# A change to a kernel

A Trainium2 kernel in raw Bass. Each change is traced through the code before it is run; then its result is given, and at the end why.

## The inputs

From the reference program:

~~~python
kernel_name = 'mk_adj_preln_d2_adj_r2_410171'
_drawn_inputs = setup_inputs
def setup_inputs(seed: int=0):
    np.random.seed(seed)
    _w = jnp.asarray
    def _rec_inputs():
        import jax
        import jax.numpy as jnp
        _gk = jax.random.key(seed)
        x = -0.0003929 + 0.9999 * jax.random.normal(jax.random.fold_in(_gk, 1), (8, 1024, 256), jnp.float32)
        _a = jax.random.bernoulli(jax.random.fold_in(_gk, 2), 0.00195312, (8, 1024, 1024))
        _a = jnp.logical_or(_a, jnp.swapaxes(_a, -1, -2))
        _a = jnp.logical_or(_a, jnp.eye(1024, dtype=bool))
        _af = _a.astype(jnp.float32)
        _af = _af * jax.random.uniform(jax.random.fold_in(_gk, 3), (8, 1024, 1024), jnp.float32, 0.05, 1)
        adj = _af
        return (x, adj)
    x, adj = _rec_inputs()
    def _L0_gnn_setup():
        import jax, jax.numpy as jnp
        import numpy as np
        B, N, C_IN, C_OUT = (8, 2048, 256, 256)
        key = jax.random.key(seed)
        k1, k2, k3, k4 = jax.random.split(key, 4)
        node_features = jax.random.normal(k1, (B, N, C_IN), dtype=jnp.float32)
        adj_matrix = jax.random.uniform(k2, (B, N, N), dtype=jnp.float32)
        W = jax.random.normal(k3, (C_IN, C_OUT), dtype=jnp.float32) / np.sqrt(C_IN)
        b = jax.random.normal(k4, (C_OUT,), dtype=jnp.float32) * 0.01
        return {'node_features': node_features, 'adj_matrix': adj_matrix, 'W': W, 'b': b}
    _L0_gnn_all = _L0_gnn_setup()
    _L0_gnn_in = {k: v for k, v in _L0_gnn_all.items() if k in ('W', 'b')}
    del _L0_gnn_all
    def _L1_gnn_setup():
        import jax, jax.numpy as jnp
        import numpy as np
        B, N, D = (8, 1024, 256)
        key = jax.random.key(seed)
        ks = jax.random.split(key, 8)
        scale = 0.5 / np.sqrt(D)
        x = jax.random.normal(ks[0], (B, N, D), dtype=jnp.float32)
        adj = jax.random.uniform(ks[1], (B, N, N), dtype=jnp.float32)
        Wq_w = jax.random.normal(ks[2], (D, D), dtype=jnp.float32) * scale
        Wk_w = jax.random.normal(ks[3], (D, D), dtype=jnp.float32) * scale
        Wv_w = jax.random.normal(ks[4], (D, D), dtype=jnp.float32) * scale
        Wq_b = jnp.zeros((D,), dtype=jnp.float32)
        Wk_b = jnp.zeros((D,), dtype=jnp.float32)
        Wv_b = jnp.zeros((D,), dtype=jnp.float32)
        return {'x': x, 'adj': adj, 'Wq_w': Wq_w, 'Wq_b': Wq_b, 'Wk_w': Wk_w, 'Wk_b': Wk_b, 'Wv_w': Wv_w, 'Wv_b': Wv_b}
    _L1_gnn_all = _L1_gnn_setup()
    _L1_gnn_in = {k: v for k, v in _L1_gnn_all.items() if k in ('Wq_w', 'Wq_b', 'Wk_w', 'Wk_b', 'Wv_w', 'Wv_b')}
    del _L1_gnn_all
    return {'x': x, 'adj': adj, 'L0_gnn_W': _L0_gnn_in['W'], 'L0_gnn_b': _L0_gnn_in['b'], 'L1_gnn_Wq_w': _L1_gnn_in['Wq_w'], 'L1_gnn_Wq_b': _L1_gnn_in['Wq_b'], 'L1_gnn_Wk_w': _L1_gnn_in['Wk_w'], 'L1_gnn_Wk_b': _L1_gnn_in['Wk_b'], 'L1_gnn_Wv_w': _L1_gnn_in['Wv_w'], 'L1_gnn_Wv_b': _L1_gnn_in['Wv_b']}
def setup_inputs(seed=0):
    import zlib
    import numpy as np
    out = dict(_drawn_inputs(seed))
    spreads = {'L1_gnn_Wq_b': (0.0, 0.1), 'L1_gnn_Wk_b': (0.0, 0.8), 'L1_gnn_Wv_b': (0.0, 0.1)}
    factors = {'L0_gnn_b': 6.888}
    for name, (base, spread) in spreads.items():
        noise = np.random.default_rng([zlib.crc32(name.encode()), seed]).standard_normal(out[name].shape)
        drawn = base * np.exp(spread * noise) if base else spread * noise
        out[name] = jnp.asarray(drawn.astype(out[name].dtype))
    for name, factor in factors.items():
        out[name] = (out[name] * factor).astype(out[name].dtype)
    return out
~~~

## The kernel

This version passes the check below. Parts that the changes do not touch are left out, as marked.

~~~python
import concourse.bass as bass
from concourse import mybir
from contextlib import ExitStack
F32 = mybir.dt.float32
F32R = mybir.dt.float32r
ALU = mybir.AluOpType
ACT = mybir.ActivationFunctionType
AX = mybir.AxisListType
P = 128
EPS = 1e-5
def build(nc, x, adj, w0, b0, wq, bq, wk, bk, wv, bv, out):
    B, N, C = x.shape
    CH = C // P
    Q = 512
    NC = N // Q
    KT = N // P
    QT = Q // P
    TILES = NC * KT
    MH = N // Q
# ... lines 20 to 28 stand in the diff
        def ps(name, shape):
# ... lines 30 to 36 stand in the diff
        x_in = sb("x_in", [P, KT, C])
        xb = sb("xb", [P, KT, C])
        hf = sb("hf", [P, 2, C])
        h0_hi = sb("h0_hi", [P, KT, C], F32R)
# ... lines 41 to 49 stand in the diff
        ht_hi = sb("ht_hi", [P, CH, N], F32R)
        ht_lo = sb("ht_lo", [P, CH, N], F32R)
        z_hi = sb("z_hi", [P, CH, N], F32R)
        z_lo = sb("z_lo", [P, CH, N], F32R)
# ... lines 54 to 60 stand in the diff
        o_sb = sb("o_sb", [P, QT, C])
        st0 = sb("st0", [P, QT, 6])
        mv0 = sb("mv0", [P, NC, QT, 2])
        ve0 = sb("ve0", [P, NC, QT])
        nm0 = sb("nm0", [P, NC, QT])
        rstd0 = sb("rstd0", [P, NC, QT])
        nmr0 = sb("nmr0", [P, NC, QT])
        st1 = sb("st1", [P, 2, 6])
        mv1 = sb("mv1", [P, 2, 2, 2])
        ve1 = sb("ve1", [P, 2, 2])
        nm1 = sb("nm1", [P, 2, 2])
        rstd1 = sb("rstd1", [P, 2, 2])
        nmr1 = sb("nmr1", [P, 2, 2])
        ident = sb("ident", [P, P])
        ones = sb("ones", [P, P])
        mhalf = sb("mhalf", [P, QT])
        w_hi = sb("w_hi", [P, CH, C], F32R)
        w_lo = sb("w_lo", [P, CH, C], F32R)
# ... lines 79 to 92 left out
        bank_t = ps("bank_t", [P, Q])
        bank_s = ps("bank_s", [P, Q])
# ... lines 95 to 100 stand in the diff
        stored = sem("stored")
        ident_zero = sem("ident_zero")
        ident_ready = sem("ident_ready")
        bprod_ready = sem("bprod_ready")
# ... lines 105 to 111 stand in the diff
        z_done = sem("z_done")
        v_done = sem("v_done")
        s_done = sem("s_done")
        pv_done = sem("pv_done")
        a_hi_ready = sem("a_hi_ready")
        a_t_ready = sem("a_t_ready")
        rsum_ready = sem("rsum_ready")
# ... lines 119 to 123 left out
        hf_ready = sem("hf_ready")
        h1_ready = sem("h1_ready")
        half_att_read = sem("half_att_read")
        a_lo_ready = sem("a_lo_ready")
        p_ready = sem("p_ready")
# ... lines 129 to 135 stand in the diff
        v_lo_ready = sem("v_lo_ready")
        gk_ready = sem("gk_ready")
        h0_hi_ready = sem("h0_hi_ready")
        h0_ready = sem("h0_ready")
        x1_ready = sem("x1_ready")
# ... lines 141 to 146 left out
        st1_ready = sem("st1_ready")
        rinv1_ready = sem("rinv1_ready")
# ... lines 149 to 152 left out
        pow1 = sem("pow1")
        ln1_ready = sem("ln1_ready")
        xb_ready = sem("xb_ready")
        x1b_ready = sem("x1b_ready")
        def nth(per, batch, n, by=1):
            value = (batch * per + (n + 1)) * by
            return max(value, 0) if isinstance(value, int) else value
# ... lines 160 to 178 left out
        def norm_steps(i, s, layer1, layer0):
            if s in (1, 2) and layer1:
                return i, 1, s - 1
            if s in (9, 10) and layer0:
                return i + 1, 0, s - 9
            return None
# ... lines 185 to 192 left out
        def end_steps(i, s, layer1, layer0):
            if s in (11, 12) and layer0:
                return "h", i + 1, s - 11
            if s in (13, 14) and layer0:
                return "z", i + 1, s - 13
            if s in (5, 6) and layer1:
                return "v", i, s + 1
            return None
        def h0_steps(i, s, layer1, layer0, after):
# ... lines 202 to 205 left out
            if s in (2, 4) and layer0:
                return [(i + 1, 3 + s // 2)]
# ... lines 208 to 229 stand in the diff
                sp.dma_start(b0_all[:, :], b0.rearrange("(a d) -> a d", a=1)
                             .to_broadcast([P, C])).then_inc(biases_in, 16)
                sp.dma_start(bv_all[:, :], bv.rearrange("(a d) -> a d", a=1)
                             .to_broadcast([P, C])).then_inc(biases_in, 16)
                with nc.allow_non_contiguous_dma(reason="two vectors of 256 down the partitions"):
                    sp.dma_start(bqk[:, 0], bq.rearrange("(t p) -> p t", p=P)).then_inc(biases_in, 16)
                    sp.dma_start(bqk[:, 1], bk.rearrange("(t p) -> p t", p=P)).then_inc(biases_in, 16)
# ... lines 237 to 264 stand in the diff
                                   ALU.add).then_inc(xb_ready, 1)
            def rstd_x(a, c):
                pool.wait_ge(st0_ready, nth(NC, a, c))
                pool.wait_ge(hf_ready, nth(KT, a - 1, QT * c + QT - 1))
                pool.tensor_tensor(rstd0[:, c], ve0[:, c], mhalf[:, 0:QT], ALU.pow).then_inc(pow0, 1)
                pool.wait_ge(pow0, nth(NC, a, c))
                pool.tensor_tensor(nmr0[:, c], nm0[:, c], rstd0[:, c], ALU.mult).then_inc(ln0_ready, 1)
            def setup():
                pool.memset(ident[:, :], 0.0).then_inc(ident_zero, 1)
# ... lines 274 to 283 left out
            def step(i, s, layer1, layer0, after, before):
                b, a = i, i + 1
                c, t = s // KT, s % KT
                if t == 1 and (before if c == 0 else layer1):
                    ob, oc = (b, 0) if c else (b - 1, 1)
                    pool.wait_ge(half_out_ready, nth(NC, ob, oc))
                    pool.wait_ge(half_att_read, nth(NC, ob, oc))
# ... lines 291 to 298 stand in the diff
                    r = QT * c + 2 * pair
                    pool.wait_ge(h1_ready, nth(KT, n, r + 1))
                    pool.tensor_tensor(x1[:, r:r + 2], x1[:, r:r + 2],
                                       bv_all[:, None, :].to_broadcast([P, 2, C]),
                                       ALU.add).then_inc(x1b_ready, 1)
                if s == 3 and layer0:
# ... lines 305 to 319 stand in the diff
            def h0_relu(a, r):
                act.wait_ge(ln0_ready, nth(NC, a, r // QT))
                act.wait_ge(h0_ready, nth(KT, a, r - 2))
# ... lines 323 to 340 stand in the diff
                    act.wait_ge(ht_done, nth(4, n, 2 * cc - 1))
                for k in range(2):
                    r = 2 * pair + k
                    act.activation(h1[:, r], x1[:, QT * cc + r], ACT.Relu,
                                   bias=nmr1[:, pair, k:k + 1],
                                   scale=rstd1[:, pair, k:k + 1]).then_inc(h1_ready, 1)
            def operation_hi(op, bank):
                kind, n, x = op
                cols = slice(Q * (x // 2), Q * (x // 2) + Q)
                if kind == "h":
                    act.wait_ge(ht_done, nth(4, n, x))
                    act.activation(ht_hi[:, x % 2, cols], bank[:, :], ACT.Copy).then_inc(ht_hi_ready, 1)
                elif kind == "z":
                    act.wait_ge(z_done, nth(4, n, x))
                    act.activation(z_hi[:, x % 2, cols], bank[:, :], ACT.Identity,
                                   bias=bz[:, x % 2:x % 2 + 1]).then_inc(z_hi_ready, 1)
                else:
                    act.wait_ge(v_done, nth(KT, n, x))
                    act.activation(v_hi[:, x, 0:C], bank[:, 0:C], ACT.Copy).then_inc(v_hi_ready, 1)
# ... lines 360 to 362 left out
            def step(i, s, layer1, layer0, after, before):
                b, a = i, i + 1
                c, t = s // KT, s % KT
                side = side_steps(i, s, layer1, layer0)
# ... lines 367 to 379 stand in the diff
                if side and s == 5:
                    operation_hi(side, op_bank(side, first))
                if layer1:
                    act.wait_ge(s_done, nth(TILES, b, s))
                    if c == 0:
                        act.wait_ge(gk_ready, nth(KT, b, t))
                    act.activation(score_bank(s, layer0), score_bank(s, layer0), ACT.Exp,
                                   bias=gk[:, t:t + 1]).then_inc(exp_ready, 1)
                if side and s != 5:
                    operation_hi(side, op_bank(side, first))
# ... lines 390 to 414 stand in the diff
                    ins.then_inc(half_att_read, 1)
                for h0 in h0_steps(i, s, layer1, layer0, after):
                    h0_relu(*h0)
                if end:
                    operation_hi(end, op_bank(end, first))
            turns(act, step, setup)
        @block.vector
# ... lines 422 to 434 stand in the diff
            def moments_x(a, c):
                for r in range(QT):
                    dve.bn_aggr(mv0[:, c, r], st0[:, r]).then_inc(mv0_ready, 1)
                dve.wait_ge(ln0_ready, nth(NC, a - 1, c))
# ... lines 439 to 448 stand in the diff
                ins.then_inc(setup_dve, 1)
                dve.wait_ge(setup_dve, links[0])
            def operation_lo(op, bank):
                kind, n, x = op
                cols = slice(Q * (x // 2), Q * (x // 2) + Q)
                if kind == "h":
                    dve.wait_ge(ht_hi_ready, nth(4, n, x))
                    dve.tensor_tensor(ht_lo[:, x % 2, cols], bank[:, :], ht_hi[:, x % 2, cols],
                                      ALU.subtract).then_inc(ht_lo_ready, 1)
                elif kind == "z":
                    dve.wait_ge(z_hi_ready, nth(4, n, x))
                    dve.scalar_tensor_tensor(z_lo[:, x % 2, cols], bank[:, :], bz[:, x % 2:x % 2 + 1],
                                             z_hi[:, x % 2, cols], ALU.add,
                                             ALU.subtract).then_inc(z_lo_ready, 1)
# ... lines 463 to 478 left out
            def first_turn(s):
# ... lines 480 to 489 left out
                if 6 <= s < 6 + 2 * CH:
# ... lines 491 to 495 left out
                    else:
                        link(dve.tensor_copy(wv_hi[:, k, 0:C + 1], att[:, CH + k, 0:C + 1]))
                        dve.tensor_tensor(wv_lo[:, k, 0:C + 1], att[:, CH + k, 0:C + 1],
                                          wv_hi[:, k, 0:C + 1], ALU.subtract)
# ... lines 500 to 503 left out
            def step(i, s, layer1, layer0, after, before):
                b, a = i, i + 1
                c, t = s // KT, s % KT
                side = side_steps(i, s, layer1, layer0)
# ... lines 508 to 516 stand in the diff
                    operation_lo(("z", b, 2), bank_t)
                    operation_lo(("z", b, 3), bank_s)
                    operation_lo(("v", b, 4), bank_t)
                if side and s == 5:
                    operation_lo(side, op_bank(side, first))
# ... lines 522 to 530 stand in the diff
                if s in (8 if first else 7, 11, 13, 14) and after:
                    stats_x(a + 1, {7: 0, 8: 0, 11: 2, 13: 4, 14: 6}[s], 2)
                if norm:
                    n, cc, pair = norm
                    dve.wait_ge(y_done, nth(4, n, 2 * cc + pair))
                    dve.wait_ge(rinv0_ready, nth(NC, n, cc))
                    dve.wait_ge(xb_ready, nth(NC, n, cc))
                    if pair == 0:
                        dve.wait_ge(half_out_ready, nth(NC, n - 1, cc))
                    else:
                        dve.wait_ge(out_ready, nth(NC, n - 1, cc + 1))
                    for k in range(2):
                        r = 2 * pair + k
                        y = (bank_s if first else bank_t)[:, C * k:C * k + C]
                        ins = dve.scalar_tensor_tensor(x1[:, QT * cc + r], y,
# ... lines 546 to 565 stand in the diff
                        dve.wait_ge(g_hi_ready, nth(4, n, 2 * (1 - c) + k))
                        dve.tensor_tensor(g_lo[:, k], agg[:, k], g_hi[:, k],
                                          ALU.subtract).then_inc(g_lo_ready, 1)
                if norm:
                    n, cc, pair = norm
                    for k in range(2):
                        dve.bn_aggr(mv1[:, pair, k], st1[:, k]).then_inc(mv1_ready, 1)
                    dve.wait_ge(mv1_ready, nth(KT, n, QT * cc + 2 * pair + 1))
                    dve.tensor_scalar(ve1[:, pair], mv1[:, pair, :, 1], EPS, None, ALU.add)
                    dve.tensor_scalar(nm1[:, pair], mv1[:, pair, :, 0], -1.0, None,
                                      ALU.mult).then_inc(st1_ready, 1)
                if t == 0 and (before if c == 0 else layer1):
                    ob, oc = (b, 0) if c else (b - 1, 1)
                    dve.wait_ge(pv_done, nth(TILES, ob, (s - 1) % TILES))
                    dve.wait_ge(half_att_read, nth(NC, ob, oc - 1))
                    dve.reciprocal(rinv1[:, :], att[:, :, C]).then_inc(rinv1_ready, 1)
# ... lines 582 to 599 stand in the diff
                    ins.then_inc(half_out_ready, 1)
# ... lines 601 to 604 left out
                if first:
# ... lines 606 to 608 left out
        def _(pe):
# ... lines 610 to 616 left out
            def weight_products():
# ... lines 618 to 634 left out
                for o in range(CH):
                    mm = pe.matmul(att[:, 0, C + CH:C + CH + 1], ones[:, :], bprod[:, o:o + 1],
                                   start=(o == 0), stop=(o == CH - 1))
                mm.then_inc(setup_pe, 1)
            def step(i, s, layer1, layer0, after, before):
                b, a = i, i + 1
# ... lines 641 to 655 stand in the diff
                    elif s > 0:
                        pe.wait_ge(p_ready, nth(TILES, b, s - (1 if layer0 or s < 3 else 2)))
                    elif before:
                        pe.wait_ge(p_ready, nth(TILES, b - 1, TILES - 1))
                    else:
                        pe.wait_ge(x1_ready, nth(4, b, 1))
                        pe.wait_ge(z_lo_ready, nth(4, b, 1))
                    rows_t = slice(P * (s % KT), P * (s % KT) + P)
                    for k in range(CH):
                        mm = three(score_bank(s, layer0),
# ... lines 666 to 668 left out
                    mm.then_inc(s_done, 1)
                def aggregate(n, tile, halves):
# ... lines 671 to 675 left out
                    pe.wait_ge(a_lo_ready, nth(TILES, n, tile))
                    for k in halves:
                        ch = slice(P * k, P * k + P)
                        mm = three(agg[:, k], h0_hi[:, m, ch], h0_lo[:, m, ch],
# ... lines 680 to 702 stand in the diff
                        pe.wait_ge(half_out_ready, nth(NC, n, tile // KT - 1))
                        pe.wait_ge(half_att_read, nth(NC, n, tile // KT - 1))
                        if not before:
                            pe.wait_ge(v_lo_ready, nth(KT, n, 2))
                    pe.wait_ge(v_lo_ready, nth(KT, n, kt))
                    pe.wait_ge(p_lo_ready, nth(TILES, n, tile))
                    for r in row_tiles:
                        q = slice(P * r, P * r + P)
                        mm = three(att[:, r, 0:VW], p_hi[:, tile % 2, q], p_lo[:, tile % 2, q],
                                   v_hi[:, kt], v_lo[:, kt], kt == 0, kt == KT - 1)
                    if r == QT - 1:
# ... lines 714 to 723 stand in the diff
                            mm = three(y_bank[:, C * r:C * r + C], g_hi[:, k, q], g_lo[:, k, q],
                                       w_hi[:, k], w_lo[:, k], k == 0, k == CH - 1)
                    mm.then_inc(y_done, 1)
                def operation(op, bank):
                    kind, n, x = op
                    cols = slice(Q * (x // 2), Q * (x // 2) + Q)
                    if kind == "h":
                        pe.wait_ge(h1_ready, nth(KT, n, QT * (x // 2) + QT - 1))
                        for r in range(QT):
                            mm = pe.transpose(bank[:, P * r:P * r + P],
                                              h1[:, r, P * (x % 2):P * (x % 2) + P], ident[:, :])
                        mm.then_inc(ht_done, 1)
                    elif kind == "z":
                        dd = slice(P * (x % 2), P * (x % 2) + P)
                        for k in range(CH):
                            pe.wait_ge(ht_lo_ready, nth(4, n, 2 * (x // 2) + k))
                            mm = three(bank[:, :], m_hi[:, k, dd], m_lo[:, k, dd],
                                       ht_hi[:, k, cols], ht_lo[:, k, cols], k == 0, k == CH - 1)
                        mm.then_inc(z_done, 1)
                    else:
                        pe.wait_ge(ht_lo_ready, nth(4, n, 2 * (x // QT) + 1))
                        rows_x = slice(P * x, P * x + P)
                        for k in range(CH):
                            mm = three(bank[:, 0:VW], ht_hi[:, k, rows_x], ht_lo[:, k, rows_x],
                                       wv_hi[:, k], wv_lo[:, k], k == 0, k == CH - 1)
                        mm.then_inc(v_done, 1)
# ... lines 750 to 763 stand in the diff
                    values(b, s - 2, range(QT - 1, QT))
                    values(*late, range(QT - 2))
                    operation(("z", b, 2), bank_t)
# ... lines 767 to 780 stand in the diff
                    scores(s)
# ... lines 782 to 824 stand in the diff
_INS = ["x", "adj", "L0_gnn_W", "L0_gnn_b", "L1_gnn_Wq_w", "L1_gnn_Wq_b", "L1_gnn_Wk_w",
        "L1_gnn_Wk_b", "L1_gnn_Wv_w", "L1_gnn_Wv_b"]
def kernel(**inputs):
# ... lines 828 to 832 left out
    for name in _INS:
        a = _np.ascontiguousarray(inputs[name])
        arrays[f"in_{name}_dram"] = a
        args.append(nc.dram_tensor(f"in_{name}_dram", a.shape, mybir.dt.from_np(a.dtype),
                                   kind="ExternalInput").ap())
# ... lines 838 to 841 left out
~~~

## The check

Each version is built for the chip and then run in the instruction-level simulator with its race detector on. The run must end, and the outputs must be finite and agree with the reference within bounds. A version can fail by a data race, a semaphore race, a deadlock, NaN or inf, wrong values, a read of memory that it has not written, or a refusal by the build. The simulator fills memory that was never written with NaN and refuses most reads of bytes that still belong to an earlier tile.

## Change 1, to the kernel above

~~~diff
--- before.py
+++ after.py
@@ -20,9 +20,12 @@
     VW = C + 2
     assert (CH, NC, KT, QT, TILES, MH) == (2, 2, 8, 4, 16, 2)
     LOOPS = B - 2
-    adj_v = adj.rearrange("b (c r p) (h m) -> b c h p r m", c=NC, p=P, h=MH)
-    x_v = x.rearrange("b (r p) d -> b p r d", p=P)
-    out_v = out.rearrange("b (c r p) d -> b c p r d", c=NC, p=P)
+    G, R, W = 4, 32, Q // 4
+    adj_v = adj.rearrange("b (c q k r) (h g w) -> b c h g r (q k) w", c=NC, q=G, k=QT, r=R, h=MH, g=G)
+    nat_v = adj.rearrange("b (c g k r) m -> b c g r k m", c=NC, g=G, k=QT, r=R)
+    x_v = x.rearrange("b (c g k r) d -> b c g r k d", c=NC, g=G, k=QT, r=R)
+    out_v = out.rearrange("b (c g k r) d -> b c g r k d", c=NC, g=G, k=QT, r=R)
+    LOAD = 16 * G
     with ExitStack() as ctx:
         def sb(name, shape, dt=F32):
             return ctx.enter_context(nc.sbuf_tensor(name, shape, dt))
@@ -30,7 +33,8 @@
             return ctx.enter_context(nc.psum_tensor(name, shape, F32))
         def sem(name):
             return ctx.enter_context(nc.semaphore(name))
-        rows = sb("rows", [P, MH, QT, Q])
+        rows = sb("rows", [P, MH, G * QT, W])
+        nat = sb("nat", [P, 2, 2, N])
         a_t = sb("a_t", [P, NC, KT, Q])
         a_hi = sb("a_hi", [P, 2, Q], F32R)
         a_lo = sb("a_lo", [P, 2, Q], F32R)
@@ -41,9 +45,7 @@
         h0_lo = sb("h0_lo", [P, KT, C], F32R)
         g_hi = sb("g_hi", [P, CH, Q], F32R)
         g_lo = sb("g_lo", [P, CH, Q], F32R)
-        scrap = sb("scrap", [P, Q])
-        rsum = sb("rsum", [P, NC, MH, QT])
-        rsum2 = sb("rsum2", [P, QT])
+        rsum = sb("rsum", [P, KT])
         rinv0 = sb("rinv0", [P, QT])
         x1 = sb("x1", [P, KT, C])
         h1 = sb("h1", [P, QT, C])
@@ -54,7 +56,7 @@
         v_hi = sb("v_hi", [P, KT, VW], F32R)
         v_lo = sb("v_lo", [P, KT, C], F32R)
         gk = sb("gk", [P, KT])
-        pf = sb("pf", [P, Q])
+        pf = sb("pf", [P, 2, Q])
         p_hi = sb("p_hi", [P, 2, Q], F32R)
         p_lo = sb("p_lo", [P, 2, Q], F32R)
         rinv1 = sb("rinv1", [P, QT])
@@ -95,6 +97,7 @@
         agg = ps("agg", [P, CH, Q])
         att = ps("att", [P, QT, Q])
         rows_in = [sem(f"rows_in{h}") for h in range(MH)]
+        nat_in = [sem(f"nat_in{u}") for u in range(2)]
         x_got = [sem(f"x_got{c}") for c in range(NC)]
         weights_in = sem("weights_in")
         biases_in = sem("biases_in")
@@ -105,7 +108,6 @@
         setup_pe = sem("setup_pe")
         setup_dve = sem("setup_dve")
         weights_ready = sem("weights_ready")
-        tr_done = sem("tr_done")
         ah_done = sem("ah_done")
         y_done = sem("y_done")
         ht_done = sem("ht_done")
@@ -129,7 +131,6 @@
         p_hi_ready = sem("p_hi_ready")
         p_lo_ready = sem("p_lo_ready")
         g_lo_ready = sem("g_lo_ready")
-        rsum2_ready = sem("rsum2_ready")
         rinv0_ready = sem("rinv0_ready")
         ht_lo_ready = sem("ht_lo_ready")
         z_lo_ready = sem("z_lo_ready")
@@ -208,22 +209,34 @@
             if s == 5 and layer0:
                 return [(i + 1, 6), (i + 1, 7)]
             return []
+        def sum_steps(s, layer0, layer1):
+            if not layer0:
+                return []
+            if layer1:
+                return [s // 2] if s % 2 else []
+            return {5: [0], 6: [1], 7: [2, 3], 9: [4], 11: [5], 13: [6], 15: [7]}.get(s, [])
         def op_bank(op, first):
             kind, n, x = op
             return att[:, x % 2 + (2 if kind == "z" else 0) if kind != "v" else x] if first else bank_t
         def score_bank(s, layer0):
             return agg[:, 0] if not layer0 and s >= 3 and s % 2 else bank_s[:, :]
-        EVENTS = {"h": 4, "z": 4, "v": KT}
         block = ctx.enter_context(nc.Block())
         @block.sync
         def _(sp):
             def load_rows(a, c, h):
-                sp.dma_start(rows[:, h], adj_v[a, c, h]).then_inc(rows_in[h], 16)
+                for g in (0, 2, 1, 3):
+                    sp.dma_start(rows[R * g:R * g + R, h], adj_v[a, c, h, g]).then_inc(rows_in[h], 16)
+            def load_nat(a, u):
+                pair = slice(2 * (u % 2), 2 * (u % 2) + 2)
+                for g in (0, 2, 1, 3):
+                    sp.dma_start(nat[R * g:R * g + R, u % 2],
+                                 nat_v[a, u // 2, g][:, pair]).then_inc(nat_in[u % 2], 16)
             def load_x(a, c):
-                half = slice(QT * c, QT * c + QT)
-                sp.dma_start(x_in[:, half], x_v[a][:, half]).then_inc(x_got[c], 16)
+                for g in (0, 2, 1, 3):
+                    sp.dma_start(x_in[R * g:R * g + R, QT * c:QT * c + QT],
+                                 x_v[a, c, g]).then_inc(x_got[c], 16)
             def setup():
-                sp.sem_inc(stored, 16)
+                sp.sem_inc(stored, LOAD)
                 load_x(0, 0)
                 load_rows(0, 0, 0)
                 load_x(0, 1)
@@ -237,28 +250,33 @@
                 for dst, src in ((w_f, w0), (wq_f, wq), (wk_f, wk), (wv_f, wv)):
                     sp.dma_start(dst, src.rearrange("(t p) d -> p t d", p=P)).then_inc(weights_in, 16)
                 load_rows(0, 0, 1)
+                load_nat(0, 0)
+                load_nat(0, 1)
             def step(i, s, layer1, layer0, after, before):
                 b, a = i, i + 1
                 c, t = s // KT, s % KT
                 if s == 5 and after:
                     sp.wait_ge(xb_ready, nth(NC, a, 1))
                     sp.wait_ge(hf_ready, nth(KT, a, KT - 1))
+                    sp.wait_ge(h0_hi_ready, nth(KT, a, KT - 1))
                     load_x(a + 1, 0)
                     load_x(a + 1, 1)
                 if t in (3, 7) and (layer0 if c == 0 else after):
-                    sp.wait_ge(tr_done, nth(TILES, a, s))
-                    sp.wait_ge(rsum_ready, nth(TILES, a, s))
+                    sp.wait_ge(a_t_ready, nth(TILES, a, s))
                     load_rows(a + c, 1 - c, t // QT)
+                    sp.wait_ge(rsum_ready, nth(KT, a, s // 2))
+                    load_nat(a + c, 2 * (1 - c) + t // QT)
                 if t == 1 and (before if c == 0 else layer1):
                     ob = b - 1 if c == 0 else b
                     sp.wait_ge(out_ready, nth(NC, ob, 2 - c))
-                    sp.dma_start(out_v[ob, 1 - c], o_sb[:, :, :]).then_inc(stored, 16)
+                    for g in range(G):
+                        sp.dma_start(out_v[ob, 1 - c, g], o_sb[R * g:R * g + R, :, :]).then_inc(stored, 16)
             turns(sp, step, setup)
-            sp.wait_ge(stored, nth(NC, B - 1, NC, 16))
+            sp.wait_ge(stored, nth(NC, B - 1, NC, LOAD))
         @block.gpsimd
         def _(pool):
             def add_b0(a, c):
-                pool.wait_ge(x_got[c], nth(1, a, 0, 16))
+                pool.wait_ge(x_got[c], nth(1, a, 0, LOAD))
                 pool.wait_ge(x1_ready, nth(4, a - 1, 2 * c + 1))
                 pool.tensor_tensor(xb[:, QT * c:QT * c + QT], x_in[:, QT * c:QT * c + QT],
                                    b0_all[:, None, :].to_broadcast([P, QT, C]),
@@ -291,8 +309,25 @@
                     pool.wait_ge(x1b_ready, nth(4, ob, 2 * oc + 1))
                     pool.tensor_tensor(o_sb[:, 2:QT], o_sb[:, 2:QT], x1[:, QT * oc + 2:QT * oc + QT],
                                        ALU.add).then_inc(out_ready, 1)
+                if layer1:
+                    pool.wait_ge(p_hi_ready, nth(TILES, b, s))
+                    pool.tensor_tensor(p_lo[:, s % 2], pf[:, s % 2], p_hi[:, s % 2],
+                                       ALU.subtract).then_inc(p_lo_ready, 1)
                 if s in (11, 15) and after:
                     rstd_x(a + 1, 0 if s == 11 else 1)
+                norm = norm_steps(i, s, layer1, layer0)
+                if norm:
+                    n, c, pair = norm
+                    pool.wait_ge(st1_ready, nth(4, n, 2 * c + pair))
+                    pool.tensor_tensor(rstd1[:, pair], ve1[:, pair], mhalf[:, 0:2],
+                                       ALU.pow).then_inc(pow1, 1)
+                    pool.wait_ge(pow1, nth(4, n, 2 * c + pair))
+                    pool.tensor_tensor(nmr1[:, pair], nm1[:, pair], rstd1[:, pair],
+                                       ALU.mult).then_inc(ln1_ready, 1)
+                if layer0:
+                    pool.wait_ge(a_hi_ready, nth(TILES, a, s))
+                    pool.tensor_tensor(a_lo[:, s % 2], a_t[:, s // KT, s % KT], a_hi[:, s % 2],
+                                       ALU.subtract).then_inc(a_lo_ready, 1)
                 ready = relu_steps(i, s - 1, layer1, layer0)
                 if ready:
                     n, c, pair = ready
@@ -305,15 +340,6 @@
                     add_b0(a, 1)
                 if s == 11 and after:
                     add_b0(a + 1, 0)
-                norm = norm_steps(i, s, layer1, layer0)
-                if norm:
-                    n, c, pair = norm
-                    pool.wait_ge(st1_ready, nth(4, n, 2 * c + pair))
-                    pool.tensor_tensor(rstd1[:, pair], ve1[:, pair], mhalf[:, 0:2],
-                                       ALU.pow).then_inc(pow1, 1)
-                    pool.wait_ge(pow1, nth(4, n, 2 * c + pair))
-                    pool.tensor_tensor(nmr1[:, pair], nm1[:, pair], rstd1[:, pair],
-                                       ALU.mult).then_inc(ln1_ready, 1)
             turns(pool, step, setup)
         @block.scalar
         def _(act):
@@ -323,18 +349,19 @@
                 act.activation(hf[:, r % 2], x_in[:, r], ACT.Relu,
                                bias=nmr0[:, r // QT, r % QT:r % QT + 1],
                                scale=rstd0[:, r // QT, r % QT:r % QT + 1]).then_inc(hf_ready, 1)
-            def row_sums(a, s):
-                c, t = s // KT, s % KT
-                if t % QT == 0:
-                    act.wait_ge(rows_in[t // QT], nth(NC, a, c, 16))
-                if t == 0:
-                    act.wait_ge(rsum2_ready, nth(NC, a - 1, c))
-                act.wait_ge(rsum_ready, nth(TILES, a, s - 1))
-                act.activation(scrap[:, :], rows[:, t // QT, t % QT], ACT.Copy,
-                               accum_out=rsum[:, c, t // QT, t % QT:t % QT + 1]).then_inc(rsum_ready, 1)
-            def tile_of_a(a, s):
-                act.wait_ge(tr_done, nth(TILES, a, s))
-                act.activation(a_t[:, s // KT, s % KT], bank_t[:, :], ACT.Copy).then_inc(a_t_ready, 1)
+                act.wait_ge(ah_done, nth(TILES, a - 1, KT + r))
+                act.activation(h0_hi[:, r], x_in[:, r], ACT.Relu,
+                               bias=nmr0[:, r // QT, r % QT:r % QT + 1],
+                               scale=rstd0[:, r // QT, r % QT:r % QT + 1]).then_inc(h0_hi_ready, 1)
+            def row_sums(a, k):
+                u = k // 2
+                act.wait_ge(nat_in[u % 2], nth(2, a, u // 2, LOAD))
+                act.wait_ge(rinv0_ready, nth(NC, a - 1, k // QT))
+                act.activation(nat[:, u % 2, k % 2], nat[:, u % 2, k % 2], ACT.Copy,
+                               accum_out=rsum[:, k:k + 1]).then_inc(rsum_ready, 1)
+            def tile_hi(a, s):
+                act.wait_ge(a_t_ready, nth(TILES, a, s))
+                act.activation(a_hi[:, s % 2], a_t[:, s // KT, s % KT], ACT.Copy).then_inc(a_hi_ready, 1)
             def h1_relu(n, cc, pair):
                 act.wait_ge(ln1_ready, nth(4, n, 2 * cc + pair))
                 if pair == 0:
@@ -367,13 +394,11 @@
                 end = end_steps(i, s, layer1, layer0)
                 first = layer0 and not layer1
                 if first:
-                    tile_of_a(a, s)
+                    act.wait_ge(ah_done, nth(TILES, a, s - 2) if s > 1 else 0)
+                    tile_hi(a, s)
                 if s == 4 and layer1:
                     operation_hi(("h", b, 2), bank_t)
                     operation_hi(("h", b, 3), bank_s)
-                    if layer0:
-                        row_sums(a, s - 2)
-                        row_sums(a, s - 1)
                     operation_hi(("z", b, 2), bank_t)
                     operation_hi(("z", b, 3), bank_s)
                     operation_hi(("v", b, 4), bank_t)
@@ -390,25 +415,25 @@
                 relu = relu_steps(i, s, layer1, layer0)
                 if relu:
                     h1_relu(*relu)
-                if s == 0 and layer1:
-                    row_sums(b, TILES - 1)
-                elif s > 0 and layer0 and not (s in (3, 4) and layer1):
-                    row_sums(a, s - 1)
+                for k in sum_steps(s, layer0, layer1):
+                    row_sums(a, k)
                 if t == 0 and (layer0 if c else layer1):
                     n = a if c else b
                     for k in range(CH):
                         if k == 0:
                             act.wait_ge(ah_done, nth(TILES, n, (s - 1) % TILES))
                         act.activation(g_hi[:, k], agg[:, k], ACT.Copy).then_inc(g_hi_ready, 1)
+                if layer1:
+                    if not layer0 and s > KT:
+                        act.wait_ge(pv_done, nth(TILES, b, s - 2))
+                    act.wait_ge(p_ready, nth(TILES, b, s))
+                    act.activation(p_hi[:, s % 2], pf[:, s % 2], ACT.Copy).then_inc(p_hi_ready, 1)
                 if layer0 and not first:
-                    act.wait_ge(p_ready, nth(TILES, a - 1, s))
-                    tile_of_a(a, s)
-                    act.wait_ge(a_t_ready, nth(TILES, a, s))
-                    act.activation(a_hi[:, s % 2], a_t[:, c, t], ACT.Copy).then_inc(a_hi_ready, 1)
+                    tile_hi(a, s)
                 if t == 0 and (before if c == 0 else layer1):
                     ob, oc = (b, 0) if c else (b - 1, 1)
                     act.wait_ge(rinv1_ready, nth(NC, ob, oc))
-                    act.wait_ge(stored, nth(NC, ob, oc, 16))
+                    act.wait_ge(stored, nth(NC, ob, oc, LOAD))
                     for r in range(2, QT):
                         ins = act.activation(o_sb[:, r], att[:, r, 0:C], ACT.Identity,
                                              scale=rinv1[:, r:r + 1])
@@ -422,13 +447,11 @@
         def _(dve):
             def h0_split(a, r):
                 dve.wait_ge(hf_ready, nth(KT, a, r))
-                dve.wait_ge(ah_done, nth(TILES, a - 1, KT + r))
-                dve.tensor_copy(h0_hi[:, r], hf[:, r % 2]).then_inc(h0_hi_ready, 1)
                 dve.wait_ge(h0_hi_ready, nth(KT, a, r))
                 dve.tensor_tensor(h0_lo[:, r], hf[:, r % 2], h0_hi[:, r],
                                   ALU.subtract).then_inc(h0_ready, 1)
             def stats_x(a, r0, tiles):
-                dve.wait_ge(x_got[r0 // QT], nth(1, a, 0, 16))
+                dve.wait_ge(x_got[r0 // QT], nth(1, a, 0, LOAD))
                 for r in range(r0, r0 + tiles):
                     dve.bn_stats(st0[:, r % QT], x_in[:, r]).then_inc(bn0, 1)
                 dve.wait_ge(bn0, nth(KT, a, r0 + tiles - 1))
@@ -439,10 +462,14 @@
                 dve.wait_ge(mv0_ready, nth(KT, a, QT * c + QT - 1))
                 dve.tensor_scalar(ve0[:, c], mv0[:, c, :, 1], EPS, None, ALU.add)
                 dve.tensor_scalar(nm0[:, c], mv0[:, c, :, 0], -1.0, None, ALU.mult).then_inc(st0_ready, 1)
-            def tile_lo(a, s):
-                dve.wait_ge(a_hi_ready, nth(TILES, a, s))
-                dve.tensor_tensor(a_lo[:, s % 2], a_t[:, s // KT, s % KT], a_hi[:, s % 2],
-                                  ALU.subtract).then_inc(a_lo_ready, 1)
+            def transpose_tile(a, s):
+                c, t = s // KT, s % KT
+                if t % QT == 0:
+                    dve.wait_ge(rows_in[t // QT], nth(NC, a, c, LOAD))
+                cols = slice(R * (t % QT), R * (t % QT) + R)
+                dve.transpose(a_t[:, c, t].rearrange("p (k q r) -> p k q r", k=QT, q=G),
+                              rows[:, t // QT, :, cols].rearrange("p (q k) r -> p k q r", q=G),
+                              ).then_inc(a_t_ready, 1)
             links = [0]
             def link(ins):
                 links[0] += 1
@@ -508,9 +535,7 @@
                 end = end_steps(i, s, layer1, layer0)
                 first = layer0 and not layer1
                 if first:
-                    dve.wait_ge(a_t_ready, nth(TILES, a, s))
-                    dve.tensor_copy(a_hi[:, s % 2], a_t[:, c, t]).then_inc(a_hi_ready, 1)
-                    tile_lo(a, s)
+                    transpose_tile(a, s)
                 if s == 4 and layer1:
                     operation_lo(("h", b, 2), bank_t)
                     operation_lo(("h", b, 3), bank_s)
@@ -522,9 +547,12 @@
                 if layer1:
                     dve.wait_ge(exp_ready, nth(TILES, b, s))
                     dve.wait_ge(a_t_ready, nth(TILES, b, s))
-                    dve.wait_ge(p_lo_ready, nth(TILES, b, s - 1))
-                    dve.tensor_tensor(pf[:, :], score_bank(s, layer0), a_t[:, c, t],
+                    dve.wait_ge(p_lo_ready, nth(TILES, b, s - 2))
+                    dve.tensor_tensor(pf[:, s % 2], score_bank(s, layer0), a_t[:, c, t],
                                       ALU.mult).then_inc(p_ready, 1)
+                    if layer0:
+                        dve.wait_ge(p_ready, nth(TILES, b, s))
+                        transpose_tile(a, s)
                 if side and s != 5:
                     operation_lo(side, op_bank(side, first))
                 norm = norm_steps(i, s, layer1, layer0)
@@ -546,20 +574,11 @@
                                                        rinv0[:, r:r + 1], xb[:, QT * cc + r],
                                                        ALU.mult, ALU.add)
                     ins.then_inc(x1_ready, 1)
-                if layer1:
-                    if not layer0 and s > KT:
-                        dve.wait_ge(pv_done, nth(TILES, b, s - 2))
-                    dve.wait_ge(p_ready, nth(TILES, b, s))
-                    dve.tensor_copy(p_hi[:, s % 2], pf[:, :]).then_inc(p_hi_ready, 1)
                 if norm:
                     dve.wait_ge(x1_ready, nth(4, n, 2 * cc + pair))
                     for k in range(2):
                         dve.bn_stats(st1[:, k], x1[:, QT * cc + 2 * pair + k]).then_inc(bn1, 1)
                     dve.wait_ge(bn1, nth(KT, n, QT * cc + 2 * pair + 1))
-                if layer1:
-                    dve.wait_ge(p_hi_ready, nth(TILES, b, s))
-                    dve.tensor_tensor(p_lo[:, s % 2], pf[:, :], p_hi[:, s % 2],
-                                      ALU.subtract).then_inc(p_lo_ready, 1)
                 if t == 0 and (layer0 if c else layer1):
                     n = a if c else b
                     for k in range(CH):
@@ -582,18 +601,14 @@
                     dve.wait_ge(rinv1_ready, nth(NC, ob, oc))
                 if t == 0 and (layer0 if c else layer1):
                     n = a if c else b
-                    dve.wait_ge(rsum_ready, nth(TILES, n, (s - 1) % TILES))
-                    dve.tensor_tensor(rsum2[:, :], rsum[:, 1 - c, 0], rsum[:, 1 - c, 1],
-                                      ALU.add).then_inc(rsum2_ready, 1)
-                    dve.wait_ge(rsum2_ready, nth(NC, n, 1 - c))
-                    dve.reciprocal(rinv0[:, :], rsum2[:, :]).then_inc(rinv0_ready, 1)
-                if layer0 and not first:
-                    tile_lo(a, s)
+                    half = QT * (1 - c)
+                    dve.wait_ge(rsum_ready, nth(KT, n, half + QT - 1))
+                    dve.reciprocal(rinv0[:, :], rsum[:, half:half + QT]).then_inc(rinv0_ready, 1)
                 if end:
                     operation_lo(end, op_bank(end, first))
                 if t == 0 and (before if c == 0 else layer1):
                     dve.wait_ge(x1b_ready, nth(4, ob, 2 * oc + 1))
-                    dve.wait_ge(stored, nth(NC, ob, oc, 16))
+                    dve.wait_ge(stored, nth(NC, ob, oc, LOAD))
                     for r in range(2):
                         ins = dve.scalar_tensor_tensor(o_sb[:, r], att[:, r, 0:C], rinv1[:, r:r + 1],
                                                        x1[:, QT * oc + r], ALU.mult, ALU.add)
@@ -641,15 +656,23 @@
                 c, t = s // KT, s % KT
                 first = layer0 and not layer1
                 y_bank = bank_s if first else bank_t
-                lo_ready = {"h": ht_lo_ready, "z": z_lo_ready, "v": v_lo_ready}
-                def bank_t_free_before():
-                    if end_before and not first:
-                        kind, n, x = end_before
-                        pe.wait_ge(lo_ready[kind], nth(EVENTS[kind], n, x))
-                    elif s == 0:
-                        pe.wait_ge(a_t_ready, nth(TILES, b, TILES - 1))
-                    elif layer0:
-                        pe.wait_ge(a_t_ready, nth(TILES, a, s - 1))
+                def bank_t_free_for(kind, n, x):
+                    if kind == "y" and x == 0:
+                        pe.wait_ge(v_lo_ready, nth(KT, n - 1, KT - 1))
+                    elif kind == "y" and x == 2:
+                        pe.wait_ge(v_lo_ready, nth(KT, n, 3))
+                    elif kind == "y":
+                        pe.wait_ge(x1_ready, nth(4, n, x - 1))
+                    elif kind == "h" and x == 1:
+                        pe.wait_ge(ht_lo_ready, nth(4, n, 0))
+                    elif kind == "z" and x < 2:
+                        pe.wait_ge(v_lo_ready, nth(KT, n, x))
+                    elif kind == "v" and x in (1, 2):
+                        pe.wait_ge(z_lo_ready, nth(4, n, x - 1))
+                    elif kind == "v" and x == 4:
+                        pe.wait_ge(z_lo_ready, nth(4, n, 2))
+                    elif kind == "v" and x > 2:
+                        pe.wait_ge(v_lo_ready, nth(KT, n, x - 1))
                 def scores(s):
                     if s == 4:
                         pe.wait_ge(z_lo_ready, nth(4, b, 3))
@@ -680,23 +703,6 @@
                                    a_hi[:, tile % 2], a_lo[:, tile % 2], m == 0, m == KT - 1)
                     if k == CH - 1:
                         mm.then_inc(ah_done, 1)
-                def transposes():
-                    if t % QT == 0:
-                        pe.wait_ge(rows_in[t // QT], nth(NC, a, c, 16))
-                    if norm and not first:
-                        pe.wait_ge(x1_ready, nth(4, norm[0], 2 * norm[1] + norm[2]))
-                    elif side and not first:
-                        kind, n, x = side
-                        pe.wait_ge(lo_ready[kind], nth(EVENTS[kind], n, x))
-                    elif s == 4 and layer1:
-                        pe.wait_ge(v_lo_ready, nth(KT, b, 4))
-                    else:
-                        bank_t_free_before()
-                    h, m = t // QT, t % QT
-                    for r in range(QT):
-                        mm = pe.transpose(bank_t[:, P * r:P * r + P], rows[:, h, r, P * m:P * m + P],
-                                          ident[:, :])
-                    mm.then_inc(tr_done, 1)
                 def values(n, tile, row_tiles):
                     kt = tile % KT
                     if kt == 0:
@@ -714,10 +720,10 @@
                         mm.then_inc(pv_done, 1)
                 def y_pair(n, cc, pair):
                     pe.wait_ge(g_lo_ready, nth(4, n, 2 * cc + 1))
-                    if pair and not (layer0 and layer1):
+                    if not first:
+                        bank_t_free_for("y", n, 2 * cc + pair)
+                    elif pair:
                         pe.wait_ge(x1_ready, nth(4, n, 2 * cc))
-                    elif not first:
-                        bank_t_free_before()
                     for r in range(2):
                         q = slice(P * (2 * pair + r), P * (2 * pair + r) + P)
                         for k in range(CH):
@@ -750,14 +756,11 @@
                 norm = norm_steps(i, s, layer1, layer0)
                 side = side_steps(i, s, layer1, layer0)
                 end = end_steps(i, s, layer1, layer0)
-                end_before = end_steps(i, s - 1, layer1, layer0) if s else None
                 late = (b - 1, TILES - 1) if s == 0 else (b, s - 1)
                 has_late = before if s == 0 else layer1
                 agg_of = (b, TILES - 1) if s == 0 else (a, s - 1)
                 has_agg = layer1 if s == 0 else layer0
                 if s == 4 and layer1:
-                    if layer0:
-                        pe.wait_ge(a_t_ready, nth(TILES, a, s - 1))
                     operation(("h", b, 2), bank_t)
                     pe.wait_ge(p_ready, nth(TILES, b, s - (1 if layer0 else 2)))
                     operation(("h", b, 3), bank_s)
@@ -767,14 +770,12 @@
                     operation(("z", b, 3), bank_s)
                     if has_agg:
                         aggregate(*agg_of, range(1))
-                    pe.wait_ge(z_lo_ready, nth(4, b, 2))
+                    bank_t_free_for("v", b, 4)
                     operation(("v", b, 4), bank_t)
                     values(*late, range(QT - 2, QT - 1))
                     scores(s)
                     if has_agg:
                         aggregate(*agg_of, range(1, CH))
-                    if layer0:
-                        transposes()
                     values(*late, range(QT - 1, QT))
                     return
                 if layer1 and (layer0 or s <= KT):
@@ -782,43 +783,28 @@
                 if layer1 and not layer0 and KT <= s < TILES - 1:
                     scores(s + 1)
                 if side and not first:
-                    if s == 5 and not layer0:
-                        pe.wait_ge(v_lo_ready, nth(KT, b, 4))
-                    else:
-                        bank_t_free_before()
-                    operation(side, op_bank(side, first))
-                if norm and not first:
+                    bank_t_free_for(*side)
+                    operation(side, bank_t)
+                if norm:
                     y_pair(*norm)
-                ahead = (QT if norm[2] == 0 else 1) if norm else 1 if s == 0 else 0
                 behind = 1 if end and s > 11 or s == 3 else 0
-                if first:
-                    transposes()
-                if norm and first:
-                    y_pair(*norm)
                 if side and first and s > 13:
                     pe.wait_ge(z_lo_ready, nth(4, side[1], s - 15))
                     operation(side, op_bank(side, first))
+                if has_late:
+                    values(*late, range(QT - behind))
                 if has_agg:
                     aggregate(*agg_of, range(CH))
                 if side and first and s == 13:
                     operation(side, op_bank(side, first))
-                if has_late and ahead:
-                    values(*late, range(ahead))
-                if layer0 and not first:
-                    transposes()
-                if has_late and ahead < QT:
-                    values(*late, range(ahead, QT - behind))
                 if end:
-                    kind, n, x = end
-                    if first and kind == "h":
+                    if first and end[0] == "h":
                         pe.wait_ge(weights_ready, 1)
-                    elif layer0 and not first:
-                        pe.wait_ge(a_t_ready, nth(TILES, a, s))
-                    elif kind == "v":
-                        pe.wait_ge(v_lo_ready, nth(KT, n, x - 1))
+                    elif not first:
+                        bank_t_free_for(*end)
                     operation(end, op_bank(end, first))
-                    if has_late and behind:
-                        values(*late, range(QT - behind, QT))
+                if has_late and behind:
+                    values(*late, range(QT - behind, QT))
                 if first and s == 4:
                     weight_products()
             turns(pe, step, setup)
~~~

### Trace

1. The diff in order.
- Views and `LOAD`: a node is now split as (c, g, k, r), and a load is four DMAs adding 64.
- Buffers: `rows` reshaped, `nat` added, `scrap` and `rsum2` removed, `rsum` is `[P, KT]`, `pf` doubled.
- Semaphores: `nat_in` added, `tr_done` and `rsum2_ready` removed.
- SP: per-quadrant loads, `load_nat`, new waits, stores split in four.
- Pool: takes over `p_lo` and `a_lo`; the norm block moves up.
- ACT: writes `h0_hi`, `a_hi` and `p_hi`, and sums rows from `nat`.
- DVE: `transpose_tile` replaces the PE transposes; the `p_hi`, `p_lo`, `a_lo` and `rsum2` work leaves.
- PE: `transposes` removed, `bank_t_free_for` replaces the waits, `values` and `aggregate` are reordered, and the last `values` call is dedented.

2. Layout. Is the block transpose consistent? `rows[32g+r, h, (q k), w]` holds row (c,q,k,r), column (h,g,w). DVE transposes 32x32 blocks, as the Trainium skill's VectorE page states. For t = 4h+m, block (k,q) lands on partition 32g+r', free 128k+32q+r. That is column node (h,g,m,r') and row node (c,q,k,r), the same (tile k, partition 32q+r) that `x_v` gives. The view has three free dims and 512 elements on both sides. Consistent.

3. Row sums. `nat_v[a, u // 2, g][:, pair]` gives k = 2(u%2)..+1, and `row_sums` uses u = k//2 and column k, so `rsum[:, k]` matches x tile k. Refill: at s=3 SP waits for `rsum_ready` k=1 and then loads u=2 into slot 0; at s=7, k=3 and u=3; at s=11, k=5 and the next batch's u=0. In the first turn k=1 is summed at s=6, and SP has already issued the next `rows` load, so nothing waits in a circle. `rsum` is overwritten only after `rinv0_ready` of the previous batch.

4. Partial DMA counts. Can 64 be met by a mixture of loads? The next load into `rows[:, h]` follows `a_t_ready` of the tile that itself waited for the full count, and `nat` follows `rsum_ready`. Each wait therefore covers one completed group.

5. Space. Growth is `nat` 16 KiB plus 2 KiB for `pf`, less 2 KiB for `scrap`. Lines 79 to 92, with the remaining buffers, are left out, so the total cannot be formed.

6. `h0_hi` from ACT. It reads `x_in`, `rstd0` and `nmr0` after `hf_ready`, and `rstd_x` waits only for `hf_ready`. Can Pool overwrite the scale early? Before s=11 Pool has waited `a_hi_ready` at s=10, which ACT raises long after the h0 work of s=5. ScalarE is strict FIFO. `x_in` is guarded by the new `h0_hi_ready` wait. The `ah_done` wait moved to ACT, and DVE inherits it through `h0_hi_ready`.

7. `a_hi` slots. In the first turn ACT waits `ah_done` of s-2. In steady turns `tile_hi(a, s)` follows `p_ready(b, s)`, hence `s_done(s)`; PE issues `scores(s)` after `aggregate(s-2)`, and matmuls complete in program order. Pool's `a_lo` write hangs on `a_hi_ready`. Both are closed.

8. `pf`, `p_hi`, `p_lo`. DVE rewrites `pf[s%2]` after `p_lo_ready(s-2)`. ACT writes `p_hi` after `s_done(s)` while layer0 runs. In the last turn scores run ahead, so it needs `act.wait_ge(pv_done, nth(TILES, b, s - 2))`. That makes the exact count of `pv_done` matter; it is counted next.

9. `values` calls per tile. `behind = 1 if end and s > 11 or s == 3 else 0` is unchanged. Before, `if has_late and behind:` sat inside `if end:`. At s=3 `end_steps` returns None (it accepts 5, 6 and 11 to 14), so row tile 3 of tile 2 was skipped at s=3 and made up at s=4 by `values(b, s - 2, range(QT - 1, QT))`. After the change the call stands outside `if end:`, so at s=3 `values(b, 2, range(3, 4))` runs. Was the s=4 call removed? The s=4 hunk ends at `operation(("h", b, 3), bank_s)`; the line `values(b, s - 2, range(QT - 1, QT))` follows it unchanged. It runs again.

10. Effect on data. Tile 2 has kt=2, so neither call sets the start flag (`kt == 0`). `att[:, 3]` accumulates the tile-2 product twice, in numerator and in the denominator column C. P slot 0 still holds tile 2, because tile 4 needs `s_done(4)`, issued later. Row tile 3 of the first half in every batch is finite and wrong.

11. Effect on counts. `if r == QT - 1:` is true in both calls, so `pv_done` rises 17 times per batch while waits use 16. At s=8 DVE waits `nth(TILES, b, 7)` = 16b+8. For b=0 the value 8 is reached after tile 6.

12. Does another wait cover batch 0? At s=8 DVE has already waited `g_hi_ready`, which follows `ah_done(a, 7)`; PE issues `values(7)` before `aggregate(7)`. So steady turns stay ordered, at s=8 and likewise at s=0.

13. Last turn, b=7, layer0 false. The wait is for 16·7+8 = 120. Seven batches gave 119, so tile 0 of batch 7 satisfies it. No g block runs at s=8. DVE's remaining link to PE is `exp_ready(8)`, from `s_done(8)`, and PE issues `scores(8)` and `scores(9)` before `values(7)`. So `dve.reciprocal(rinv1[:, :], att[:, :, C])` is unordered with the matmuls of tile 7 writing `att`: a read against a PE write in the same PSUM banks. At s=9 ACT's `pv_done` wait for tile 7 (120) is also stale, so `p_hi[1]` may be rewritten while `values(7)` reads it.

14. Other PE waits, briefly. `bank_t_free_for` for "v" with x=4 waits `z_lo_ready` 2, for "y" with x=2 waits `v_lo_ready` 3; each follows the preceding `bank_t` user as far as the printed steps show. `side_steps` is left out.

15. Weighing. The dedent duplicates one matmul group on every schedule. That makes values wrong at the final comparison, and it also makes `pv_done` run ahead, leaving the last turn's `att` and `p_hi` accesses unordered. The race detector meets those during the run, before outputs are compared. Forecast: a data race, with wrong values as the alternative if the run reaches the comparison.

Verdict before the run: it fails with a data race (chance of passing: 4 in 100).

### Result

The version failed with a data race.

~~~text
PsumBankConflict: PSUM bank conflict (core 0): DVE READ(att) and the earlier PE WRITE(att) both use PSUM bank 4, partitions 0-31, and nothing orders them: the earlier instruction is PE instruction #4060 and engine DVE is only synchronized with PE instructions through #4052.
Prior Instruction I-4780 :  PE Matmult out=[dt.float32@att_set:[[2048, 128], [1, 256]]] in=[dt.float32r@v_lo_set+1792:[[2048, 128], [1, 256]], dt.float32r@p_hi_set+512:[[1024, 128], [1, 128]]] start_tensor_calc=False stop_tensor_calc=False tile_size=(128, 128) tile_position=(0, 0) 
Current Instruction I-2778 : DVE Reciprocal wait:S[half_att_read]>=14 out=[dt.float32@rinv1_set:[[4, 128], [1, 4]]] in=[dt.float32@att_set+256:[[2048, 128], [512, 4]]]  update:S[rinv1_ready]++1
~~~

## Trying a fix

Step 13 found this fault. `half_att_read>=14` marks s=8 of batch 7; `v_lo_set+1792` is kt=7, `p_hi_set+512` the odd slot, so I-4780 belongs to `values(7)`. The dedented call's surplus `pv_done` counts, one per batch, let the reciprocal through early.

~~~diff
--- before.py
+++ after.py
@@ -804,6 +804,6 @@
                         bank_t_free_for(*end)
                     operation(end, op_bank(end, first))
-                if has_late and behind:
-                    values(*late, range(QT - behind, QT))
+                    if has_late and behind:
+                        values(*late, range(QT - behind, QT))
                 if first and s == 4:
                     weight_products()
~~~

With the call back inside `if end:`, step 3 leaves row tile 3 to step 4, while steps 12 to 14 still finish their own. `pv_done` rises 16 times per batch, so 120 means tile 7 of batch 7, and tile 2 is added once. No buffer or semaphore is added. The remaining risk is a wrong value or a late wait that the race hid; the run had already reached the last batch, which makes that small. Chance of passing: 94 in 100.

The patched version passed the check.

The pass confirms the single `pv_done` count and the product added once in the simulator; the patched version was not run on a chip. The patch cures the fault and adds no wait. It gives up one dedent of the change, and with it the call at `s == 3`. By the printed code, dropping `values(b, s - 2, range(QT - 1, QT))` at `s == 4` would also leave one call; no run tested that.

## Why change 1 failed

The rule that decides the case is that a wait for a count stands for a given tile when each tile raises the semaphore once, in order. Before the change `if end:` kept that true, because `end_steps` returns None at `s == 3`.

A chip would be harmed (not run). Accumulating matmuls add wherever the written bit is set, so the doubled product is certain. The Trainium skill's PSUM page adds that overlapping PE writes and VectorE reads in one bank and quadrant raise an error and spoil the read.

The trace in hindsight. The forecast was right for the right cause. Steps 9, 11 and 13 decided it, and step 13 named the very pair that the report shows. Step 12 is supported by the first report falling in batch 7.

Recounted: step 4 has a false detail. The `a_t_ready` that SP awaits at t 3 or 7 belongs to the last tile of its group of four, while only the group's first tile waits for the full count (`if t % QT == 0:`). DVE issues the four transposes in order, so the step's conclusion holds. Step 6 says that `rstd_x` waits only for `hf_ready`; it also has `pool.wait_ge(st0_ready, nth(NC, a, c))`, which does not touch the conclusion.

The doubled sum of step 10 and the stale `p_hi` wait of step 13 follow from the code but were not reported; the patched version has neither, since the same indentation removes both. Step 6 (earlier `h0_steps` lines), step 14 (`side_steps`) and the unformed total in step 5 rest on left-out lines. The patched version keeps those parts, and its pass settles them for the build and the simulator only.

To carry over. When a call that increments a counted semaphore moves out of a condition, list every trip on which it now runs, look for another call already covering that trip, and recount increments per batch against each wait, through to the last turn where other orderings drop away.
